# A change to a kernel

A Trainium2 kernel in Tile for eight cores. Each change is traced through the code before it is run; then its result is given, and at the end why.

## The inputs

From the reference program:

~~~python
kernel_name = 'mk_conv_preact_d2_conv_nchw32_5022cd'
~~~

The reference program's inputs, by name, type and shape, before any split over the cores:

~~~text
x: bfloat16 [16, 32, 256, 256]
L0_conv_weight: bfloat16 [32, 32, 64, 64]
L0_conv_bias: bfloat16 [32, 1, 1]
L1_conv_weight: bfloat16 [32, 32, 3, 3]
L1_conv_gamma: bfloat16 [32]
L1_conv_beta: bfloat16 [32]
L1_conv_running_mean: bfloat16 [32]
L1_conv_running_var: bfloat16 [32]
~~~

## The kernel

This version passes the check below.

~~~python
import numpy as np
import concourse.bass as bass
from concourse import mybir
from concourse.libnrt import (
    PhysicalAddress,
    get_dma_mask_from_physical,
    logical_to_physical_core_id,
)
F16 = mybir.dt.float16
BF = mybir.dt.bfloat16
F32 = mybir.dt.float32
ACT = mybir.ActivationFunctionType
ALU = mybir.AluOpType
AX = mybir.AxisListType
G8 = [list(range(8))]
RING = 10
def input_shard_spec():
    return {}
def _tables():
    n = 256
    ang = 2.0 * np.pi / n
    def cos(k):
        k = np.asarray(k) % n
        q = np.round(np.cos(ang * k) * 2.0**40) / 2.0**40
        return q
    def sin(k):
        return cos(np.asarray(k) - 64)
    f = 96 + np.arange(64)
    h = np.arange(128)
    a = np.zeros((128, 2, 128))
    for t in range(2):
        a[:, t, :64] = cos(np.outer(h + 128 * t, f))
        a[:, t, 64:] = sin(np.outer(h + 128 * t, f))
    a[:, :, 96] = 1.0
    b = np.zeros((128, 2, 2, 128))
    for t in range(2):
        c, s = cos(np.outer(h + 128 * t, f)), sin(np.outer(h + 128 * t, f))
        b[:, 0, t, :64], b[:, 0, t, 64:] = c, s
        b[:, 1, t, :64], b[:, 1, t, 64:] = -s, c
    b /= 16.0
    p = np.arange(64)
    fu = 96 + 8 * ((p % 32) // 4) + 4 * (p // 32) + p % 4
    row = (np.arange(256) - 9) % 256
    d = np.stack([cos(np.outer(fu, row)), sin(np.outer(fu, row))], axis=1) / 16.0
    w = np.arange(256)
    c, s = cos(np.outer(f, w)), sin(np.outer(f, w))
    e = np.concatenate([c + s, c - s], axis=0) / 16.0
    return (x.astype(np.float16) for x in (a, b, d, e))
def kernel(tc, ins, outs):
    nc = tc.nc
    x, wt_in = ins["x"], ins["L0_conv_weight"]
    out = outs[0]
    ta, tb, td, te = _tables()
    ch = np.arange(128) % 32
    gmask = (ch[:, None] // 2 == np.arange(16)[None, :]).astype(np.float32)
    pairm = 0.5 * (np.arange(32)[:, None] // 2 == ch[None, :] // 2).astype(np.float32)
    ta_d = nc.inline_tensor(ta, name="tab_a")
    tb_d = nc.inline_tensor(tb, name="tab_b")
    td_d = nc.inline_tensor(td, name="tab_d")
    te_d = nc.inline_tensor(te, name="tab_e")
    id_d = nc.inline_tensor(np.eye(128, dtype=np.float32), name="tab_id")
    gm_d = nc.inline_tensor(gmask, name="tab_gm")
    rep_d = nc.inline_tensor((np.arange(32)[:, None] == ch[None, :]).astype(np.float16), name="tab_rep")
    pm_d = nc.inline_tensor(pairm, name="tab_pm")
    with (
        tc.sbuf_pool(name="const", bufs=1) as cp,
        tc.sbuf_pool(name="work", bufs=1) as wp,
        tc.psum_pool(name="ps", bufs=1) as pp,
    ):
        A = cp.tile([128, 2, 128], F16, name="A")
        B = cp.tile([128, 2, 2, 128], F16, name="B")
        D = cp.tile([64, 2, 256], F16, name="D")
        E = cp.tile([128, 256], F16, name="E")
        idf = cp.tile([128, 128], F32, name="idf")
        idb = cp.tile([128, 128], BF, name="idb")
        gm = cp.tile([128, 16], F32, name="gm")
        pm = cp.tile([32, 128], F32, name="pm")
        ones = cp.tile([128, 128], F32, name="ones")
        rep = cp.tile([32, 128], F16, name="rep")
        tiny = cp.tile([128, 1], F32, name="tiny")
        nc.scalar.dma_start(out=A[:], in_=ta_d[:])
        nc.scalar.dma_start(out=idf[:], in_=id_d[:])
        nc.vector.memset(ones[:], 1.0)
        nc.scalar.activation(tiny[:], ones[:, 0:1], ACT.Sqrt)
        land = [[cp.tile([128, 4, 8 * 256], BF, name=f"land{d}{h}") for h in range(2)] for d in range(2)]
        W = cp.tile([128, 32, 256], BF, name="W")
        XM = cp.tile([128, 2, 8, 2, 128], F16, name="XM")
        SA = cp.tile([128, RING, 258], BF, name="SA")
        SB = cp.tile([128, RING, 258], BF, name="SB")
        for eo in range(2):
            nc.gpsimd.memset(XM[64 * eo : 64 * eo + 32, 1], 0.0)
            nc.gpsimd.memset(XM[64 * eo + 32 : 64 * eo + 64, 0], 0.0)
        for S in (SA, SB):
            nc.gpsimd.memset(S[:, :, 0:1], 0.0)
            nc.gpsimd.memset(S[:, :, 257:258], 0.0)
        gate = [None]
        def set_gate():
            gate[0] = nc.cur_bb.bb.instructions[-1].name
        def hold(inst):
            tc.add_manual_dep(
                inst.ins, gate[0],
                mybir.DependencyInfo(mybir.DependencyClass.Sync, mybir.DependencyReason.DATA),
                reason="loads behind the exchange",
            )
        xh_tiles = {}
        pid_s = nc.sync.partition_id()
        xb = [x[bass.ds(pid_s + 8 * b, 1)] for b in range(2)]
        prm = cp.tile([32, 5 + 288], BF, name="prm")
        def load_xh(b, k, held=False):
            t = wp.tile([128, 8, 256], BF, name="xh", tag="x4", bufs=9)
            ld = nc.sync.dma_start(
                out=t[:],
                in_=xb[b][:, 4 * k : 4 * k + 4].rearrange("o c (t p) w -> p (o c t) w", p=128),
            )
            if held:
                hold(ld)
            xh_tiles[b, k] = t
        raw = land[1][1][:].rearrange("p a (o m) -> p (a o) m", m=256)
        def load_w():
            def src(r, n):
                return wt_in[:, :, bass.ds(r, n), :].rearrange("i o u v -> i o (u v)")
            nc.sync.dma_start(out=raw[96:128], in_=src(57 - pid_s * 8, 4))
            nc.sync.dma_start(out=raw[64:96, :, 0:192], in_=src(61 - pid_s * 8, 3))
            nc.sync.dma_start(out=raw[64:96, :, 192:256], in_=src((64 - pid_s * 8) % 64, 1))
            for par in range(2):
                nc.sync.dma_start(out=W[32 * par : 32 * par + 32], in_=src(pid_s * 8 + 4 * par, 4))
        def flip_w():
            rv = raw[64:128].rearrange("p o (u v) -> p o u v", v=64)
            wv = W[64:128].rearrange("p o (u v) -> p o u v", v=64)
            nc.vector.tensor_copy(wv[:, :, :, 0], rv[:, :, ::-1, 0])
            for uu in range(4):
                nc.vector.tensor_copy(wv[:, :, uu, 1:64], rv[:, :, 3 - uu, 63:0:-1])
        def load_rows(t, b, g0, n):
            xr = xb[b].rearrange("o c (g r) w -> r (o c) g w", r=4)
            for q in range(1, 4):
                nc.sync.dma_start(out=t[32 * q : 32 * q + 32], in_=xr[q - 1][:, g0 : g0 + n])
            if g0 == 0:
                nc.sync.dma_start(out=t[0:32, 1:n], in_=xr[3][:, 0 : n - 1])
                nc.sync.dma_start(out=t[0:32, 0:1], in_=xr[3][:, 63:64])
            else:
                nc.sync.dma_start(out=t[0:32], in_=xr[3][:, g0 - 1 : g0 + n - 1])
        xa = {}
        def load_xw(b, us):
            t = wp.tile([128, 2, 256], BF, name="xw", tag="xw", bufs=2)
            load_rows(t, b, 62 if us < 0 else 0, 2)
            xa[b, us] = t
        def load_xa(b, c):
            t = wp.tile([128, 8, 256], BF, name="xa", tag="x4", bufs=9)
            load_rows(t, b, 8 * c, 8)
            xa[b, c] = t
        names = ["L0_conv_bias", "L1_conv_gamma", "L1_conv_beta", "L1_conv_running_mean", "L1_conv_running_var"]
        def load_params():
            nc.scalar.dma_start(out=gm[:], in_=gm_d[:])
            nc.scalar.dma_start(out=B[:], in_=tb_d[:])
            with nc.allow_non_contiguous_dma(reason="small parameter loads"):
                for j, nm in enumerate(names):
                    ap = ins[nm][:]
                    ap = ap.rearrange("c a b -> c (a b)") if len(ap.shape) == 3 else ap.unsqueeze(1)
                    nc.gpsimd.dma_start(out=prm[:, j : j + 1], in_=ap)
                nc.gpsimd.dma_start(
                    out=prm[:, 5:].rearrange("i (o k) -> i o k", k=9),
                    in_=ins["L1_conv_weight"].rearrange("o i a b -> i o (a b)"),
                )
            nc.gpsimd.dma_start(out=pm[:], in_=pm_d[:])
            nc.gpsimd.dma_start(out=rep[:], in_=rep_d[:])
            nc.gpsimd.dma_start(out=D[:], in_=td_d[:])
            nc.gpsimd.dma_start(out=E[:], in_=te_d[:])
        vf = cp.tile([128, 5], F32, name="vf")
        sh = cp.tile([128, 6], F32, name="sh")
        bias, gam, bet, mu, var_ = (vf[:, j : j + 1] for j in range(5))
        t0, inv, svec, nS, bs, bd = (sh[:, j : j + 1] for j in range(6))
        sg = cp.tile([128, 9, 32], F32, name="sg")
        ws = cp.tile([128, 9, 32], F16, name="ws")
        LW = cp.tile([128, 6, 3, 32], F16, name="LW")
        def prep_params():
            v = nc.vector
            nc.gpsimd.memset(LW[:], 0.0)
            v.tensor_copy(idb[:], idf[:])
            pps = pp.tile([128, 293], F32, name="pps", tag="g", bufs=1)
            nc.tensor.matmul(pps[:], rep[:], prm[:], start=True, stop=True)
            v.tensor_copy(vf[:], pps[:, 0:5])
            v.tensor_scalar(
                sg[:], pps[:, 5:].rearrange("p (o k) -> p k o", k=9), 0.0, 2.0, ALU.is_ge, ALU.mult
            )
            v.tensor_scalar(t0, var_, 1e-5, None, ALU.add)
            nc.scalar.activation(t0, t0, ACT.Sqrt)
            v.reciprocal(t0, t0)
            v.tensor_tensor(inv, t0, gam, ALU.mult)
            v.tensor_tensor(t0, mu, inv, ALU.mult)
            v.tensor_tensor(svec, bet, t0, ALU.subtract)
            v.tensor_scalar(nS, svec, -1.0, 0.0, ALU.mult, ALU.add)
            v.tensor_tensor(bs, bias, svec, ALU.add)
            dg = cp.tile([32, 32], F32, name="dg")
            v.tensor_scalar(dg[:], idf[0:32, 0:32], sh[0:32, 1:2], None, ALU.mult)
            ips = pp.tile([128, 33], F32, name="ips", tag="g", bufs=1)
            nc.tensor.matmul(ips[:, 0:32], ones[0:32, :], dg[:], start=True, stop=True)
            nc.tensor.matmul(ips[:, 32:33], pm[:], vf[0:32, 0:1], start=True, stop=True)
            v.tensor_tensor(bd, bias, ips[:, 32:33], ALU.subtract)
            v.scalar_tensor_tensor(
                ws[:], sg[:], -1.0, ips[:, 0:32].unsqueeze(1).to_broadcast([128, 9, 32]), ALU.add, ALU.mult
            )
        def prep_weights():
            taps = [
                {3: 0, 0: 1, 1: 2},
                {0: 0, 1: 1, 2: 2},
                {1: 0, 2: 1, 3: 2},
                {2: 0, 3: 1, 0: 2},
                {1: 1, 2: 2},
                {3: 0, 0: 1},
            ]
            for v, m in enumerate(taps):
                for q, kh in m.items():
                    nc.vector.tensor_copy(
                        LW[32 * q : 32 * q + 32, v], ws[32 * q : 32 * q + 32, 3 * kh : 3 * kh + 3]
                    )
        Tt, Pt, sts = {}, {}, {}
        SQ = {0: ["ad", "pd", "ad", "pd", "ad", "pd", "pd", "pp"], 1: ["pp"] * 8}
        def stage1(b, k):
            if k == 0:
                Tt[b] = wp.tile([128, 2, 128, 32], F16, name="T", tag="T", bufs=1)
                Pt[b] = wp.tile([128, 2, 16], F32, name="P", tag="P", bufs=2)
            T, P = Tt[b], Pt[b]
            xt = xh_tiles[b, k]
            tp, gr = [], {}
            for e, sq in enumerate(SQ[b][k]):
                g = 2 * k + e
                if sq == "d":
                    junk = wp.tile([128, 1024], BF, name="junk", tag="x1s", bufs=3)
                    xs = xt[:, 4 * e : 4 * e + 4, :].rearrange("p a w -> p (a w)")
                    nc.vector.scalar_tensor_tensor(
                        junk[:], xs, 1.0, xs, ALU.mult, ALU.mult, accum_out=P[:, 1, g : g + 1]
                    )
            for e, sq in enumerate(SQ[b][k]):
                g = 2 * k + e
                tps = pp.tile([128, 2, 2, 128], F32, name="tps", tag="a", bufs=3)
                blks = [
                    (im, w, t, xt[:, 2 * (2 * e + im) + t, 128 * w : 128 * w + 128])
                    for im in range(2) for w in range(2) for t in range(2)
                ]
                for im, w, t, blk in blks:
                    nc.tensor.matmul(tps[:, im, w, :], blk, A[:, t, :], start=t == 0, stop=t == 1)
                if sq == "p":
                    gram = pp.tile([128, 128], F32, name="gram", tag="g", bufs=1)
                    for n, (_, _, _, blk) in enumerate(blks):
                        nc.tensor.matmul(gram[:], blk, blk, start=n == 0, stop=n == 7)
                nc.scalar.activation(
                    T[:, :, :, 2 * g : 2 * g + 2].rearrange("p w u i -> p i w u"),
                    tps[:], ACT.Copy, scale=1.0 / 16.0,
                )
                if sq == "a":
                    junk = wp.tile([128, 1024], BF, name="junk", tag="x1s", bufs=3)
                    xs = xt[:, 4 * e : 4 * e + 4, :].rearrange("p a w -> p (a w)")
                    nc.scalar.activation(junk[:], xs, ACT.Square, accum_out=P[:, 1, g : g + 1])
                if sq == "p":
                    junk = wp.tile([128, 128], F32, name="junk", tag="junk", bufs=1)
                    nc.vector.scalar_tensor_tensor(
                        junk[:], gram[:], 1.0, idf[:], ALU.mult, ALU.mult, accum_out=P[:, 1, g : g + 1]
                    )
                nc.vector.tensor_reduce(P[:, 0, g : g + 1], tps[:, :, :, 96], AX.XY, ALU.add)
        def stats(b):
            P = Pt[b]
            junk = wp.tile([128, 128], F32, name="junk", tag="junk", bufs=1)
            jf = junk[:, 0:16]
            sps = pp.tile([128, 2, 16], F32, name="sps", tag="g", bufs=1)
            nc.tensor.matmul(
                sps[:].rearrange("p a g -> p (a g)"), ones[:], P[:].rearrange("p a g -> p (a g)"),
                start=True, stop=True,
            )
            st = wp.tile([128, 6], F32, name="st", tag="st", bufs=2)
            for s in range(2):
                nc.vector.scalar_tensor_tensor(
                    jf, sps[:, s, :], 1.0 / 131072.0, gm[:], ALU.mult, ALU.mult, accum_out=st[:, s : s + 1]
                )
            nc.vector.tensor_tensor(st[:, 2:3], st[:, 0:1], st[:, 0:1], ALU.mult)
            nc.vector.tensor_tensor(st[:, 3:4], st[:, 1:2], st[:, 2:3], ALU.subtract)
            nc.vector.tensor_scalar(st[:, 3:4], st[:, 3:4], 0.0, 1e-5, ALU.max, ALU.add)
            nc.scalar.activation(st[:, 4:5], st[:, 3:4], ACT.Sqrt)
            nc.vector.reciprocal(st[:, 4:5], st[:, 4:5])
            sts[b] = st
        def sign_bias(b):
            st = sts[b]
            nc.vector.tensor_tensor(st[:, 5:6], bd, st[:, 0:1], ALU.subtract)
        def stage2(b):
            T = Tt[b]
            Fq = wp.tile([128, 8, 2, 2, 64], F16, name="Fq", tag="FM", bufs=1)
            def part(t):
                fps = pp.tile([128, 2, 2, 128], F32, name="fps", tag="a", bufs=3)
                for s2 in range(2):
                    for j in range(2):
                        us = [8 * (2 * t + s2) + 2 * cg + j for cg in range(4)]
                        terms = [(0, 0), (0, 1), (1, 0), (1, 1)]
                        for n, (cs, w) in enumerate(terms):
                            for cg in range(4):
                                u = us[cg]
                                last = 1 if u == 32 else 3
                                if n > last:
                                    continue
                                nc.tensor.matmul(
                                    fps[32 * cg : 32 * cg + 32, s2, j, :],
                                    T[:, w, 64 * cs + u, :], B[:, cs, w, :],
                                    start=n == 0, stop=n == last,
                                    tile_position=(0, 32 * cg),
                                )
                return fps
            def evac(t, fps):
                rstd = sts[b][:, 4:5]
                for s2 in range(2):
                    o = Fq[:, 2 * t + s2].rearrange("p e j v -> p j e v")
                    i = fps[:, s2].rearrange("p j (e v) -> p j e v", v=64)
                    if s2:
                        nc.scalar.activation(o, i, ACT.Identity, scale=rstd)
                    else:
                        nc.vector.tensor_scalar(o, i, rstd, None, ALU.mult)
            stats(b)
            fps0 = part(0)
            fps1 = part(1)
            evac(0, fps0)
            fps2 = part(2)
            evac(1, fps1)
            fps3 = part(3)
            evac(2, fps2)
            evac(3, fps3)
            return Fq
        def a2a_in(cc, sem, Fq):
            n = 0
            for par in range(2):
                for eo in range(2):
                    p0 = 64 * eo + 32 * par
                    n += cc.remote_dma_broadcast_einops(
                        XM[p0 : p0 + 32, par],
                        Fq[64 * par : 64 * par + 64, :, eo].rearrange("p s j v -> p s (j v)"),
                        remote_sem=sem, rearrange="R (c i) S m -> S i R c m", sizes={"c": 2},
                    )
            return n
        mps = {}
        def mix_banks(b):
            for k in range(4):
                mps[k] = pp.tile([128, 16, 32], F32, name="mps", tag="xc"[k // 2], bufs=2)
                nc.vector.memset(mps[k][:], 0.0)
        def mix(b):
            M = wp.tile([128, 4, 16, 32], F16, name="M", tag="FM", bufs=1)
            XMv = XM[:].rearrange("p a r c m -> p (a r) c m")
            for k in range(4):
                for v4 in range(16):
                    for vq in range(4):
                        v = 16 * vq + v4
                        nc.tensor.matmul(
                            mps[k][32 * vq : 32 * vq + 16, v4, :],
                            XMv[:, :, k // 2, 64 * (k % 2) + v], W[:, :, 64 * k + v],
                            start=True, stop=True, tile_position=(0, 32 * vq),
                        )
                if k % 2:
                    nc.scalar.activation(M[:, k], mps[k][:], ACT.Copy)
                else:
                    nc.vector.tensor_copy(M[:, k], mps[k][:])
            return M
        def a2a_out(cc, sem, M, Tin):
            n = 0
            for vq in range(4):
                n += cc.remote_dma_broadcast_einops(
                    Tin[:, vq, :],
                    M[32 * vq : 32 * vq + 16].rearrange("p k v o -> p k (v o)"),
                    remote_sem=sem, rearrange="R (p S) k m -> S (p R k) m", sizes={"p": 2, "k": 4},
                )
            return n
        Tvs, Gs = {}, {}
        def untangle(b, Tin):
            Tv = wp.tile([64, 32, 64], F16, name="Tv", tag="FM", bufs=1)
            for vq in range(4):
                o = Tv[:, :, 16 * vq : 16 * vq + 16].rearrange("p o v -> p v o")
                i = Tin[:, vq].rearrange("p (v o) -> p v o", o=32)
                if vq % 2:
                    nc.scalar.activation(o, i, ACT.Copy)
                else:
                    nc.vector.tensor_copy(o, i)
            Tvs[b] = Tv
            Gs[b] = wp.tile([128, 256, 32], F16, name="G", tag="T" if b else "G", bufs=1)
        def inverse1(b, half):
            Tv, G = Tvs[b], Gs[b]
            hs = slice(128 * half, 128 * half + 128)
            for o4 in range(8):
                gps = pp.tile([128, 4, 128], F32, name="gps", tag="a", bufs=3)
                for oi in range(4):
                    for cs in range(2):
                        nc.tensor.matmul(
                            gps[64 * cs : 64 * cs + 64, oi, :], Tv[:, 4 * o4 + oi, :], D[:, cs, hs],
                            start=True, stop=True, tile_position=(0, 64 * cs),
                        )
                dst = G[:, hs, 4 * o4 : 4 * o4 + 4].rearrange("p h c -> p c h")
                if o4 % 2:
                    nc.scalar.activation(dst, gps[:], ACT.Copy)
                else:
                    nc.vector.tensor_copy(dst, gps[:])
        x1s_t = {}
        def sign_unit(b, us):
            st, G = sts[b], Gs[b]
            pos = 2 * (us + 1) % RING
            ur = us % 32
            if us < 0:
                xt = xa[b, -1][:]
            elif us == 32:
                xt = xa[b, 32][:]
            else:
                xt = xa[b, us // 4][:, 2 * (us % 4) : 2 * (us % 4) + 2, :]
            xps = pp.tile([128, 2, 256], F32, name="xps", tag="x", bufs=2)
            nc.tensor.matmul(xps[:], idb[:], xt, start=True, stop=False, skip_group_check=True)
            for s in range(2):
                g = (2 * ur + s + 2) % 64
                nc.tensor.matmul(
                    xps[:, s, :], G[:, 4 * g : 4 * g + 4, :].rearrange("p h c -> p (h c)"), E[:],
                    start=False, stop=True, skip_group_check=True,
                )
            nc.scalar.activation(SA[:, pos : pos + 2, 1:257], xps[:], ACT.Sign, bias=st[:, 5:6])
            if 0 <= us < 32:
                x1s = wp.tile([128, 2, 256], F32, name="x1s", tag="x1s", bufs=3)
                nc.scalar.activation(x1s[:], xps[:], ACT.Identity, bias=bs)
                x1s_t[b, us] = x1s
            nc.vector.tensor_copy(SB[64:128, pos : pos + 2, 1:257], SA[64:128, pos : pos + 2, 1:257])
            if pos == 0:
                nc.vector.tensor_copy(SB[0:64, RING - 1, 1:257], SA[0:64, 0, 1:257])
                nc.vector.tensor_copy(SB[0:64, 0, 1:257], SA[0:64, 1, 1:257])
            else:
                nc.vector.tensor_copy(SB[0:64, pos - 1 : pos + 1, 1:257], SA[0:64, pos : pos + 2, 1:257])
        def conv_unit(b, u, ost, so):
            pos = 2 * (u + 1) % RING
            prv = (pos - 1) % RING
            cps = pp.tile([128, 2, 256], F32, name="cps", tag="c", bufs=2)
            def mm(qo, var, kw, rhs, dst, start, stop):
                nc.tensor.matmul(
                    dst, LW[:, var, kw, :], rhs, start=start, stop=stop, tile_position=(0, 32 * qo),
                )
            jobs = []
            for qo in range(4):
                o = cps[32 * qo : 32 * qo + 32]
                if qo in (1, 2):
                    parts = [(qo, SA, pos, 2, o)]
                    if qo == 1 and u == 0:
                        parts = [(4, SA, pos, 1, o[:, 0:1]), (1, SA, pos + 1, 1, o[:, 1:2])]
                elif qo == 3:
                    parts = [(3, SB, pos, 2, o)]
                else:
                    if u == 0:
                        parts = [(5, SB, prv, 1, o[:, 0:1]), (0, SB, pos, 1, o[:, 1:2])]
                    elif pos == 0:
                        parts = [(0, SB, prv, 1, o[:, 0:1]), (0, SB, pos, 1, o[:, 1:2])]
                    else:
                        parts = [(0, SB, prv, 2, o)]
                seq = []
                for var, S, p0, n, dst in parts:
                    for kw in range(3):
                        seq.append((qo, var, kw, S[:, p0 : p0 + n, kw : kw + 256], dst, kw == 0, kw == 2))
                jobs.append(seq)
            for i in range(max(map(len, jobs))):
                for seq in jobs:
                    if i < len(seq):
                        mm(*seq[i])
            nc.vector.scalar_tensor_tensor(
                ost[:, so : so + 2, :], cps[:], nS, x1s_t.pop((b, u))[:], ALU.max, ALU.add
            )
        def store(src, r0, n, b, g0, q):
            orow = out[8 * b + r0 : 8 * b + r0 + n].rearrange("b c (g r) w -> r (b c) g w", r=4)
            src = src.rearrange("p (g w) -> p g w", w=256)
            g1 = g0 + src.shape[1]
            if q:
                nc.sync.dma_start(out=orow[q - 1][:, g0:g1], in_=src)
            elif g0 == 0:
                nc.sync.dma_start(out=orow[3][:, 0 : g1 - 1], in_=src[:, 1:])
                nc.sync.dma_start(out=orow[3][:, 63:64], in_=src[:, 0:1])
            else:
                nc.sync.dma_start(out=orow[3][:, g0 - 1 : g1 - 1], in_=src)
        ARRIVE = [(1, 2, 3), (4, 5, 6, 7)]
        def arms():
            for arm in tc.SwitchCoreId([mybir.EngineType.Pool], n=128):
                rank = arm.logical % 8
                base = arm.logical - rank
                ids = [logical_to_physical_core_id(base + r, arm.node_id_4) for r in range(8)]
                phys = [PhysicalAddress.from_phys(i, node_id=arm.node_id_4) for i in ids]
                if rank:
                    masks = {rank: get_dma_mask_from_physical(ids[rank], ids[0])}
                else:
                    masks = [get_dma_mask_from_physical(i, ids[0]) for i in ids]
                yield rank, phys, masks
        def ship(cc, k, b, g0, n, ost):
            flat = ost[:, 0:n].rearrange("p g w -> p (g w)")
            wide = slice(0, 256 * n)
            arrived, credit = cc.sems[4 * (k % 2) :][:2], cc.sems[4 * (k % 2) + 2 :][:2]
            def own():
                for q in range(4):
                    store(flat[32 * q : 32 * q + 32], 0, 1, b, g0, q)
            if k == 0:
                with tc.If(pid_s < 1):
                    own()
            for rank, phys, masks in arms():
                for h, grp in enumerate(ARRIVE):
                    L = land[k % 2][h]
                    if rank == 0:
                        if k >= 2:
                            for r in grp:
                                cc.remote_sem_update(
                                    credit[h], pid=phys[r].pnc, routing_id=phys[r].rid,
                                    dma_engine_mask=1 << (masks[r].bit_length() - 1), release=[L[:]],
                                )
                        else:
                            cc.wait_entry_barrier(synchronizes=[L[:]])
                        cc.wait_inc(
                            arrived[h], 4 * sum(bin(masks[r]).count("1") for r in grp), acquire=[L[:]]
                        )
                    elif rank in grp:
                        if k >= 2:
                            cc.wait_inc(credit[h], 1, block_collective=True)
                        p0 = 32 * (rank % 4)
                        for q in range(4):
                            cc.remote_dma(
                                L[p0 : p0 + 32, q, wide], flat[32 * q : 32 * q + 32],
                                remote_sem=arrived[h], pid=phys[0].pnc, routing_id=phys[0].rid,
                                dma_engine_mask=masks[rank],
                            )
            for h, grp in enumerate(ARRIVE):
                L = land[k % 2][h]
                with tc.If(pid_s < 1):
                    p0 = 32 * (grp[0] % 4)
                    for q in range(4):
                        store(L[p0 : p0 + 32 * len(grp), q, wide], grp[0], len(grp), b, g0, q)
                    if h and k:
                        own()
        def send_in(cc, sem, b):
            n = a2a_in(cc, sem, stage2(b))
            set_gate()
            cc.wait_inc(sem, n, acquire=[XM[:]])
        def send_out(cc, sem, b):
            n = a2a_out(cc, sem, mix(b), Tins[b])
            set_gate()
            cc.wait_inc(sem, n, acquire=[Tins[b][:]])
        Tins = [wp.tile([64, 4, 512], F16, name="Tin", tag="Tin", bufs=2) for _ in range(2)]
        later = {}
        def at(b, u, *fns):
            later.setdefault((b, u), []).extend(fns)
        for u, k in {5: 4, 7: 5, 9: 6, 11: 7}.items():
            at(0, u, lambda k=k: stage1(1, k))
        at(0, 1, lambda: inverse1(0, 1), lambda: load_xa(0, 5))
        at(0, 7, lambda: load_xa(0, 6))
        at(0, 11, lambda: load_xa(0, 7), lambda: load_xw(0, 32))
        at(0, 15, lambda: send_in(cc, cc.sems[8], 1), lambda: sign_bias(1), lambda: load_xw(1, -1), lambda: load_xa(1, 0))
        at(0, 19, lambda: mix_banks(1), lambda: send_out(cc, cc.sems[9], 1), lambda: load_xa(1, 1))
        at(0, 23, lambda: untangle(1, Tins[1]), lambda: inverse1(1, 0), lambda: load_xa(1, 2))
        at(0, 27, lambda: inverse1(1, 1), lambda: load_xa(1, 3))
        at(0, 31, lambda: load_xa(1, 4))
        for c in range(5, 8):
            at(1, 4 * c - 17, lambda c=c: load_xa(1, c))
        at(1, 11, lambda: load_xw(1, 32))
        chunks = {0: [2, 2] + [4] * 7, 1: [4] * 8}
        with tc.manual_schedule():
            load_params()
            for k in range(8):
                load_xh(0, k)
            load_w()
            load_xh(1, 0)
            mix_banks(0)
            for k in range(8):
                stage1(0, k)
            with tc.collective(replica_groups=G8, shared_outs=[XM[:]], sems=1) as cc:
                send_in(cc, cc.sems[0], 0)
            for k in range(1, 7):
                load_xh(1, k, k == 1)
            flip_w()
            stage1(1, 0)
            prep_params()
            sign_bias(0)
            prep_weights()
            with tc.collective(replica_groups=G8, shared_outs=[Tins[0][:]], sems=1) as cc:
                send_out(cc, cc.sems[0], 0)
            shared = [XM[:], Tins[1][:]] + [L[:] for pair in land for L in pair]
            load_xh(1, 7, True)
            load_xw(0, -1)
            for c in range(5):
                load_xa(0, c)
            for k in range(1, 4):
                stage1(1, k)
            untangle(0, Tins[0])
            inverse1(0, 0)
            done = 0
            with tc.collective(replica_groups=G8, shared_outs=shared, sems=10) as cc:
                for b in range(2):
                    for us in range(-1, 2):
                        sign_unit(b, us)
                    u = 0
                    for nu in chunks[b]:
                        ost = wp.tile([128, 8, 256], BF, name="ost", tag="ost", bufs=3)
                        for j in range(nu):
                            if u + 2 <= 32:
                                sign_unit(b, u + 2)
                            conv_unit(b, u, ost, 2 * j)
                            if j == nu - 1:
                                ship(cc, done, b, 2 * (u - j), 2 * nu, ost)
                                done += 1
                            for fn in later.get((b, u), ()):
                                fn()
                            u += 1
~~~

## The check

Each version is built for the chip and then run in the instruction-level simulator with its race detector on. The run must end, and the outputs must be finite and agree with the reference within bounds. A version can fail by a data race, a semaphore race, a deadlock, NaN or inf, wrong values, a read of memory that it has not written, or a refusal by the build. The simulator fills memory that was never written with NaN and refuses most reads of bytes that still belong to an earlier tile. Tile gives a tile its slot at its first write; tiles of one tag take their slots in the order in which the code first writes them, while other ready work may be reordered; a deadlock over slots is found when the kernel is built.

## Change 1, to the kernel above

~~~diff
--- before.py
+++ after.py
@@ -14,6 +14,7 @@
 AX = mybir.AxisListType
 G8 = [list(range(8))]
 RING = 10
+CREDIT = 4
 def input_shard_spec():
     return {}
 def _tables():
@@ -82,7 +83,11 @@
         nc.scalar.dma_start(out=idf[:], in_=id_d[:])
         nc.vector.memset(ones[:], 1.0)
         nc.scalar.activation(tiny[:], ones[:, 0:1], ACT.Sqrt)
-        land = [[cp.tile([128, 4, 8 * 256], BF, name=f"land{d}{h}") for h in range(2)] for d in range(2)]
+        pair = cp.tile([128, 2, 4, 1024], BF, name="pair")
+        land = [
+            [cp.tile([128, 4, 1024], BF, name=f"land{d}{h}")[:] if h == 0 or d < 2 else pair[:, d - 2] for h in range(2)]
+            for d in range(4)
+        ]
         W = cp.tile([128, 32, 256], BF, name="W")
         XM = cp.tile([128, 2, 8, 2, 128], F16, name="XM")
         SA = cp.tile([128, RING, 258], BF, name="SA")
@@ -115,7 +120,7 @@
             if held:
                 hold(ld)
             xh_tiles[b, k] = t
-        raw = land[1][1][:].rearrange("p a (o m) -> p (a o) m", m=256)
+        raw = pair[:].rearrange("p d a (o m) -> p (d a o) m", m=256)
         def load_w():
             def src(r, n):
                 return wt_in[:, :, bass.ds(r, n), :].rearrange("i o u v -> i o (u v)")
@@ -483,7 +488,8 @@
         def ship(cc, k, b, g0, n, ost):
             flat = ost[:, 0:n].rearrange("p g w -> p (g w)")
             wide = slice(0, 256 * n)
-            arrived, credit = cc.sems[4 * (k % 2) :][:2], cc.sems[4 * (k % 2) + 2 :][:2]
+            d = k % 4
+            arrived, credit = cc.sems[3 * d : 3 * d + 2], cc.sems[3 * d + 2]
             def own():
                 for q in range(4):
                     store(flat[32 * q : 32 * q + 32], 0, 1, b, g0, q)
@@ -491,23 +497,18 @@
                 with tc.If(pid_s < 1):
                     own()
             for rank, phys, masks in arms():
+                if rank == 0:
+                    if k >= 4:
+                        cc.remote_sem_update_broadcast(credit, release=land[d])
+                    else:
+                        cc.wait_entry_barrier(synchronizes=land[d])
+                elif k >= 4:
+                    cc.wait_inc(credit, CREDIT, block_collective=True)
                 for h, grp in enumerate(ARRIVE):
-                    L = land[k % 2][h]
+                    L = land[d][h]
                     if rank == 0:
-                        if k >= 2:
-                            for r in grp:
-                                cc.remote_sem_update(
-                                    credit[h], pid=phys[r].pnc, routing_id=phys[r].rid,
-                                    dma_engine_mask=1 << (masks[r].bit_length() - 1), release=[L[:]],
-                                )
-                        else:
-                            cc.wait_entry_barrier(synchronizes=[L[:]])
-                        cc.wait_inc(
-                            arrived[h], 4 * sum(bin(masks[r]).count("1") for r in grp), acquire=[L[:]]
-                        )
+                        cc.wait_inc(arrived[h], 4 * sum(bin(masks[r]).count("1") for r in grp), acquire=[L])
                     elif rank in grp:
-                        if k >= 2:
-                            cc.wait_inc(credit[h], 1, block_collective=True)
                         p0 = 32 * (rank % 4)
                         for q in range(4):
                             cc.remote_dma(
@@ -516,7 +517,7 @@
                                 dma_engine_mask=masks[rank],
                             )
             for h, grp in enumerate(ARRIVE):
-                L = land[k % 2][h]
+                L = land[d][h]
                 with tc.If(pid_s < 1):
                     p0 = 32 * (grp[0] % 4)
                     for q in range(4):
@@ -540,15 +541,15 @@
         at(0, 1, lambda: inverse1(0, 1), lambda: load_xa(0, 5))
         at(0, 7, lambda: load_xa(0, 6))
         at(0, 11, lambda: load_xa(0, 7), lambda: load_xw(0, 32))
-        at(0, 15, lambda: send_in(cc, cc.sems[8], 1), lambda: sign_bias(1), lambda: load_xw(1, -1), lambda: load_xa(1, 0))
-        at(0, 19, lambda: mix_banks(1), lambda: send_out(cc, cc.sems[9], 1), lambda: load_xa(1, 1))
+        at(0, 15, lambda: send_in(cc, cc.sems[12], 1), lambda: sign_bias(1), lambda: load_xw(1, -1), lambda: load_xa(1, 0))
+        at(0, 19, lambda: mix_banks(1), lambda: send_out(cc, cc.sems[13], 1), lambda: load_xa(1, 1))
         at(0, 23, lambda: untangle(1, Tins[1]), lambda: inverse1(1, 0), lambda: load_xa(1, 2))
         at(0, 27, lambda: inverse1(1, 1), lambda: load_xa(1, 3))
         at(0, 31, lambda: load_xa(1, 4))
         for c in range(5, 8):
             at(1, 4 * c - 17, lambda c=c: load_xa(1, c))
         at(1, 11, lambda: load_xw(1, 32))
-        chunks = {0: [2, 2] + [4] * 7, 1: [4] * 8}
+        chunks = {0: [2] * 16, 1: [2] * 16}
         with tc.manual_schedule():
             load_params()
             for k in range(8):
@@ -569,7 +570,7 @@
             prep_weights()
             with tc.collective(replica_groups=G8, shared_outs=[Tins[0][:]], sems=1) as cc:
                 send_out(cc, cc.sems[0], 0)
-            shared = [XM[:], Tins[1][:]] + [L[:] for pair in land for L in pair]
+            shared = [XM[:], Tins[1][:]] + [L for both in land for L in both]
             load_xh(1, 7, True)
             load_xw(0, -1)
             for c in range(5):
@@ -579,13 +580,13 @@
             untangle(0, Tins[0])
             inverse1(0, 0)
             done = 0
-            with tc.collective(replica_groups=G8, shared_outs=shared, sems=10) as cc:
+            with tc.collective(replica_groups=G8, shared_outs=shared, sems=14) as cc:
                 for b in range(2):
                     for us in range(-1, 2):
                         sign_unit(b, us)
                     u = 0
                     for nu in chunks[b]:
-                        ost = wp.tile([128, 8, 256], BF, name="ost", tag="ost", bufs=3)
+                        ost = wp.tile([128, 4, 256], BF, name="ost", tag="ost", bufs=6)
                         for j in range(nu):
                             if u + 2 <= 32:
                                 sign_unit(b, u + 2)
~~~

### Trace

1. The diff, in order.
 - `CREDIT = 4` is a new constant, awaited later.
 - `land` goes from 2x2 tiles of [128, 4, 2048] to four depths of two [128, 4, 1024] APs. Two of these are slices of the new tile `pair`.
 - `raw` moves from `land[1][1]` to `pair`.
 - `ship` takes `d = k % 4`, two `arrived` semaphores and one `credit` per depth.
 - The seven per-core updates become one `remote_sem_update_broadcast`, awaited as `CREDIT`. The entry barrier and credit waits move out of the `h` loop.
 - `L[:]` becomes `L` in the acquire, and the stores use `land[d][h]`.
 - The input and output exchanges of batch 1 use sems 12 and 13.
 - `chunks` becomes sixteen twos per batch. `shared` is flattened from APs. `sems` becomes 14. `ost` becomes [128, 4, 256] with six slots.

2. Space. `land` took 4 x 4 x 2048 x 2 = 65,536 B per partition. Now there are four h=0 tiles and two h=1 tiles, 6 x 8,192 = 49,152 B, and `pair` adds 2 x 4 x 1024 x 2 = 16,384 B, again 65,536 B. `ost` took 3 x 4,096 B and takes 6 x 2,048 B, both 12,288 B. There is no growth.

3. Shapes of `raw`. `p d a (o m) -> p (d a o) m` with m=256 gives o=4 and 2 x 4 x 4 = 32 rows of 256. `src(57 - pid_s * 8, 4)` is [32, 32, 256], which matches `raw[96:128]`. The other two loads fill columns 0:192 and 192:256 of partitions 64:96. Partitions 64:128 are therefore written before `flip_w` reads them.

4. Can a landing transfer overwrite `raw` before `flip_w` reads it? `pair[:, 0]` and `pair[:, 1]` serve d=2 and d=3, first landing at k=2 and k=3. Both slices are in `shared_outs`, and rank 0 runs `cc.wait_entry_barrier(synchronizes=land[d])` for k=0 to 3. `flip_w` stands before that collective. The landing core's local reads are therefore tied to the shared output, as they were for `land[1][1]`. This closes on the `shared` list and the barrier for those k.

5. Chunks. Each has nu=2, so `ship` gets n=4, and `wide` is 0:1024, exactly the last dimension of `L`. `ost` offsets are 0 and 2, inside four rows. For k=0, g0=0: q=0 stores src rows 1:4 to groups 0:3, and row 0 to group 63. For k=15, u=31, j=1, g0=60: q=0 stores groups 59:63 and q=1..3 store 60:64. Group 63 of q=0 came from k=0. Coverage is complete without overlap. Batch 1 uses k=16..31 and repeats this.

6. Do the `later` hooks still run at the right place? They are keyed by (b, u) and run after any `ship` of that u. At u=15 the chunk ends, `ship` k=7 is traced, then `send_in`. At u=19, k=9 is followed by `send_out`. All cores trace the same order. Every u from 0 to 31 still occurs in both batches, so no hook is skipped.

7. Semaphore indices. d=0 uses 0,1 and 2; d=3 uses 9,10 and 11. Sems 12 and 13 serve the exchanges, the total is 14, and no index is shared. The slice `cc.sems[3 * d : 3 * d + 2]` has two entries, matching `arrived[h]`.

8. Arrival counts. Each sending rank issues four `remote_dma` calls for its group with `masks[rank]`. Rank 0 waits for four times the summed mask popcounts. This is unchanged per h. Could k=4's arrivals on d=0 meet k=0's wait? A sender at k=4 first waits for credit, and rank 0 issues that after its k=0 waits and after the stores that `release=land[d]` names. Those increments are ordered.

9. Depth reuse. At k=4 the release covers both halves of `land[0]`, which the k=0 stores read under `pid_s < 1`. The sender's single `cc.wait_inc(credit, CREDIT, block_collective=True)` stands before both groups, and each sender belongs to only one. Merging two credits into one therefore drops no protection. At k=31, d=3, the credit follows k=27's stores. Seven credits go to each depth, k=4..7 through 28..31, with seven waits on each nonzero rank.

10. Can credit for k=8 arrive while a rank still waits for k=4's? Rank 0 releases k=8 only after both groups' k=4 arrivals, and each arrival follows that rank's wait. All seven senders are covered by `ARRIVE`. The increments of two rounds cannot mix on any sender.

11. Is 4 the amount that one broadcast adds? The old call fixed one engine by `1 << (masks[r].bit_length() - 1)` and was awaited as 1. The new call has no mask. The printed lines do not give its increment per destination, and the Trainium skill does not say. A true amount below 4 would hang at k=4; a larger one would leave surplus that a later wait could meet. The named constant shows a chosen count.

12. Does rank 0 receive its own broadcast? The old loop visited only ranks 1 to 7. If the broadcast includes its sender, rank 0's `credit` grows without any wait on it. No wait on rank 0 could be met wrongly, since rank 0 takes the other branch. Only the order against the collective's final clear could matter, and that is not printed.

13. `ost` slots. Six tiles of four rows span the same twelve chunk-units as before. Slot reuse at k=6 needs k=0's transfers done. Those depend on no credit, and k=4's credit depends only on k=0's stores. The wait chain always points to earlier k, so it has no cycle. The finish at k=31 adds no later dependency.

14. Transfer engines: one cross-core transfer moves 32 partitions of 1024 contiguous bf16 elements, well below the descriptor limits in the Trainium skill's "DMA: Bandwidth & Descriptors". No transposing DMA is added, so its remote-write hazard is not touched.

15. Weighing. Shapes, space, coverage, arrival counts and credit ordering close. The riskiest new access is the k=4 remote write into `land[0]`, closed by `release=land[d]` and the `CREDIT` wait, provided the broadcast adds exactly four. The remaining risks are a hang from a wrong constant and a semaphore race from rank 0's own increments. Neither is established by a printed line. The forecast leans to a pass with substantial doubt.

Verdict before the run: it passes the check (chance of passing: 58 in 100).

### Result

The version deadlocked.

~~~text
concourse.bass_interp.DeadlockException: Deadlock detected!
 Core 2 deadlocked waiting for Sem105 (collective_4_88), sem=2 is_ge 4 in instruction I-52551
 Core 2 deadlocked waiting for Sem136 (DMAHOSTGEN1_88), sem=112 is_ge 192 in instruction I-56315
~~~

## Trying a fix

Step 11 left this open. Core 2 holds 2 in Sem105 and waits for 4, the amount of `cc.wait_inc(credit, CREDIT, block_collective=True)`. Sem105 is therefore a `credit` slot, likely that of d=0 at k=4. A pushed broadcast adds 2 to every receiver, so `CREDIT = 4` asks for twice what one round brings. Core 2's second line, 112 of 192, likely waits behind the withheld sends. The repair needs the constant 2. Step 12 left a linked slip. By the same push rule, 16 from eight senders, the sender is likely a receiver too. Rank 0 announces nothing, so the join pads its slot by the other arms' count while its own broadcast adds 2 more, which no wait counts or orders. Turning the `elif` into `if` lets rank 0 count its own 2 each round, right after signalling, and makes all arms announce the same total.

~~~diff
--- before.py
+++ after.py
@@ -15,5 +15,5 @@
 G8 = [list(range(8))]
 RING = 10
-CREDIT = 4
+CREDIT = 2
 def input_shard_spec():
     return {}
@@ -503,5 +503,5 @@
                     else:
                         cc.wait_entry_barrier(synchronizes=land[d])
-                elif k >= 4:
+                if k >= 4:
                     cc.wait_inc(credit, CREDIT, block_collective=True)
                 for h, grp in enumerate(ARRIVE):
~~~

Each round from k=4 on now brings 2 and consumes 2, and a round on the same depth is signalled only after all arrivals of the previous one, so counts cannot mix. Space is unchanged. The new risk is rank 0: if the signalling broadcast skips its sender, core 0 hangs at k=4 with 0 of 2. The count of 16 from eight senders speaks against that. A race hidden behind the early hang is the other doubt. Chance of passing: 70 in 100.

The patched version passed the check.

The run confirms the constant 2 and, with the wait passing on core 0, that rank 0 receives its own broadcast; it was not run on a chip. The patch cures the hang. No run tried the constant alone, so the semaphore fault on rank 0 is not proven. `block_collective=True` also holds rank 0's later signals and waits of the collective until its own credit lands, more order than a declared count needs; the rest of the change stays.

## Why change 1 failed

The deciding rule is that a pushed broadcast adds 2 to each receiver per sender, a settled amount of the tools, while a blocking wait for more holds the very sends that the next credit for that depth depends on. Before the change, `remote_sem_update` pinned one engine, was awaited as 1 and went to ranks 1 to 7 alone, so no count reached rank 0.

A chip would hang too: the Trainium skill's page "Debugging Trainium Hangs" lists unsatisfiable semaphore waits as a cause.

The trace in hindsight. Step 11 asked the right question, "Is 4 the amount that one broadcast adds?", and predicted a hang at k=4 for a smaller amount. It then noted that "The named constant shows a chosen count", and step 15 let the pass rest on "provided the broadcast adds exactly four". The removed call was awaited as 1 and the new call passes no mask, so neither the old 1 nor a popcount supported 4. For the broadcasts in `a2a_in` and `a2a_out`, `send_in` and `send_out` await the returned `n`, never a literal.

Step 12 is too quick in holding that rank 0's own increments could matter only for the final clear. Rank 0's arm announced nothing on `credit` while the other arms announced `CREDIT`, so the join pads rank 0 up and the broadcast adds to the same slot unannounced. The patched version gives rank 0 a matching wait.

Step 10 holds for the seven senders that it names, but it does not cover the eighth receiver, rank 0. Step 13's order of waits says nothing about the amount awaited.

To carry over. When per-core semaphore updates become one broadcast, compute what a single broadcast adds to each receiver, the sender included, and compare it with every awaited constant. A wait above that amount hangs if no further increment comes or if the next one depends on what the wait holds.
